# Expert-rank prefix counts in the routed MLP stage: per-tile all-ones matmuls replaced by Vector-engine running sums and a single matmul

A Trainium2 kernel in raw Bass, reviewed for correctness before it was run.

## The reference

~~~python
import numpy as np
import jax
import jax.numpy as jnp
def _softmax(x, axis=-1):
    return jax.nn.softmax(x, axis=axis)
def _gelu(x):
    return jax.nn.gelu(x, approximate=True)
def _silu(x):
    return jax.nn.silu(x)
def _sigmoid(x):
    return jax.nn.sigmoid(x)
def _layernorm(x, axis=-1, eps=1e-05):
    m = jnp.mean(x, axis=axis, keepdims=True)
    v = jnp.var(x, axis=axis, keepdims=True)
    return (x - m) / jnp.sqrt(v + eps)
def _scatter_add(tgt, idx, src, axis=0):
    return tgt.at[idx].add(src)
def _segment_sum(src, seg, n):
    return jax.ops.segment_sum(src, seg, n)
kernel_name = 'mk_vit_tower_d2_tok_img512_r4_bbe458'
def setup_inputs(seed: int=0):
    np.random.seed(seed)
    _w = jnp.asarray
    def _rec_inputs():
        import jax
        import jax.numpy as jnp
        _rk = jax.random.key(seed)
        x = -0.000147625 + 0.999875 * jax.random.normal(jax.random.fold_in(_rk, 1), (128, 3, 224, 224), jnp.float32)
        return x
    x = _rec_inputs()
    def _L0_tok_setup():
        import jax, jax.numpy as jnp
        import numpy as np
        N_PATCHES = 8
        PATCH = 28
        C = 3
        IN_D = C * PATCH * PATCH
        HID = 128
        SEQ = N_PATCHES * N_PATCHES + 1
        def _positional_embedding(seq_len, dim):
            i = np.arange(seq_len)[:, None].astype(np.float32)
            j = np.arange(dim)[None, :].astype(np.float32)
            ang = i / np.power(100000.0, j / dim)
            pe = np.where(j % 2 == 0, np.sin(ang), np.cos(ang))
            return jnp.asarray(pe, dtype=jnp.float32)
        key = jax.random.key(seed)
        k1, k2, k3, k4 = jax.random.split(key, 4)
        B = 64
        X = jax.random.normal(k1, (B, C, 224, 224), dtype=jnp.float32)
        bound = 1.0 / np.sqrt(IN_D)
        W = jax.random.uniform(k2, (HID, IN_D), minval=-bound, maxval=bound, dtype=jnp.float32)
        b = jax.random.uniform(k3, (HID,), minval=-bound, maxval=bound, dtype=jnp.float32)
        class_token = jax.random.uniform(k4, (1, HID), dtype=jnp.float32)
        pos_embed = _positional_embedding(SEQ, HID)
        return {'X': X, 'W': W, 'b': b, 'class_token': class_token, 'pos_embed': pos_embed}
    _L0_tok_all = _L0_tok_setup()
    _L0_tok_in = {k: v for k, v in _L0_tok_all.items() if k in ('W', 'b', 'class_token', 'pos_embed')}
    del _L0_tok_all
    def _L0_attn_setup():
        import jax, jax.numpy as jnp
        import numpy as np
        B, N, DIM = (4, 512, 128)
        H, DH, ORDER, TOPK = (8, 64, 3, 64)
        INNER = H * DH
        SCALE = DH ** (-0.5)
        key = jax.random.key(seed)
        ks = jax.random.split(key, 6)
        x = jax.random.normal(ks[0], (B, N, DIM), dtype=jnp.float32)
        Wqkv = jax.random.normal(ks[1], (DIM, 3 * INNER), dtype=jnp.float32) * DIM ** (-0.5)
        bqkv = jax.random.normal(ks[2], (3 * INNER,), dtype=jnp.float32) * 0.01
        Wout = jax.random.normal(ks[3], (INNER, DIM), dtype=jnp.float32) * INNER ** (-0.5)
        bout = jax.random.normal(ks[4], (DIM,), dtype=jnp.float32) * 0.01
        alphas_raw = jnp.ones((ORDER, H), dtype=jnp.float32) / ORDER
        return {'x': x, 'Wqkv': Wqkv, 'bqkv': bqkv, 'Wout': Wout, 'bout': bout, 'alphas_raw': alphas_raw}
    _L0_attn_all = _L0_attn_setup()
    _L0_attn_in = {k: v for k, v in _L0_attn_all.items() if k in ('Wqkv', 'bqkv', 'Wout', 'bout', 'alphas_raw')}
    del _L0_attn_all
    def _L0_ffn_setup():
        import jax, jax.numpy as jnp
        import numpy as np
        E = 64
        K = 2
        CAP = 128
        H = 128
        FFN = 512
        B, S = (8, 1024)
        key = jax.random.key(seed)
        ks = jax.random.split(key, 6)
        hidden_states = jax.random.normal(ks[0], (B, S, H), dtype=jnp.float32)
        router_w = jax.random.normal(ks[1], (E, H), dtype=jnp.float32) * (0.01 / np.sqrt(H))
        w1 = jax.random.normal(ks[2], (FFN, H), dtype=jnp.float32) * (1.0 / np.sqrt(H))
        b1 = jnp.zeros((FFN,), dtype=jnp.float32)
        w2 = jax.random.normal(ks[3], (H, FFN), dtype=jnp.float32) * (1.0 / np.sqrt(FFN))
        b2 = jnp.zeros((H,), dtype=jnp.float32)
        return {'hidden_states': hidden_states, 'router_w': router_w, 'w1': w1, 'b1': b1, 'w2': w2, 'b2': b2}
    _L0_ffn_all = _L0_ffn_setup()
    _L0_ffn_in = {k: v for k, v in _L0_ffn_all.items() if k in ('router_w', 'w1', 'b1', 'w2', 'b2')}
    del _L0_ffn_all
    def _L1_attn_setup():
        import jax, jax.numpy as jnp
        import numpy as np
        import math
        HEADS = 8
        DIM_HEAD = 64
        key = jax.random.key(seed)
        k1, k2, k3 = jax.random.split(key, 3)
        b, n, dim = (4, 512, 128)
        inner = HEADS * DIM_HEAD
        x = jax.random.normal(k1, (b, n, dim), dtype=jnp.float32)
        W_qkv = jax.random.normal(k2, (dim, 4 * inner), dtype=jnp.float32) * dim ** (-0.5)
        W_out = jax.random.normal(k3, (2 * inner, dim), dtype=jnp.float32) * (2 * inner) ** (-0.5)
        b_out = jnp.zeros((dim,), dtype=jnp.float32)
        return {'x': x, 'W_qkv': W_qkv, 'W_out': W_out, 'b_out': b_out}
    _L1_attn_all = _L1_attn_setup()
    _L1_attn_in = {k: v for k, v in _L1_attn_all.items() if k in ('W_qkv', 'W_out', 'b_out')}
    del _L1_attn_all
    def _L1_ffn_setup():
        import jax, jax.numpy as jnp
        import numpy as np
        B, S, H, E, K = (8, 1024, 128, 8, 2)
        key = jax.random.key(seed)
        ks = jax.random.split(key, 7)
        s_h = 1.0 / np.sqrt(H)
        s_2h = 1.0 / np.sqrt(2 * H)
        return {'x': jax.random.normal(ks[0], (B, S, H), dtype=jnp.float32), 'gate_w': jax.random.uniform(ks[1], (H, E), minval=-s_h, maxval=s_h, dtype=jnp.float32), 'gate_b': jax.random.uniform(ks[2], (E,), minval=-s_h, maxval=s_h, dtype=jnp.float32), 'w1': jax.random.uniform(ks[3], (E, H, 2 * H), minval=-s_h, maxval=s_h, dtype=jnp.float32), 'b1': jax.random.uniform(ks[4], (E, 2 * H), minval=-s_h, maxval=s_h, dtype=jnp.float32), 'w2': jax.random.uniform(ks[5], (E, 2 * H, H), minval=-s_2h, maxval=s_2h, dtype=jnp.float32), 'b2': jax.random.uniform(ks[6], (E, H), minval=-s_2h, maxval=s_2h, dtype=jnp.float32)}
    _L1_ffn_all = _L1_ffn_setup()
    _L1_ffn_in = {k: v for k, v in _L1_ffn_all.items() if k in ('gate_w', 'gate_b', 'w1', 'b1', 'w2', 'b2')}
    del _L1_ffn_all
    return {'x': x, 'L0_tok_W': _L0_tok_in['W'], 'L0_tok_b': _L0_tok_in['b'], 'L0_tok_class_token': _L0_tok_in['class_token'], 'L0_tok_pos_embed': _L0_tok_in['pos_embed'], 'L0_attn_Wqkv': _L0_attn_in['Wqkv'], 'L0_attn_bqkv': _L0_attn_in['bqkv'], 'L0_attn_Wout': _L0_attn_in['Wout'], 'L0_attn_bout': _L0_attn_in['bout'], 'L0_attn_alphas_raw': _L0_attn_in['alphas_raw'], 'L0_ffn_router_w': _L0_ffn_in['router_w'], 'L0_ffn_w1': _L0_ffn_in['w1'], 'L0_ffn_b1': _L0_ffn_in['b1'], 'L0_ffn_w2': _L0_ffn_in['w2'], 'L0_ffn_b2': _L0_ffn_in['b2'], 'L1_attn_W_qkv': _L1_attn_in['W_qkv'], 'L1_attn_W_out': _L1_attn_in['W_out'], 'L1_attn_b_out': _L1_attn_in['b_out'], 'L1_ffn_gate_w': _L1_ffn_in['gate_w'], 'L1_ffn_gate_b': _L1_ffn_in['gate_b'], 'L1_ffn_w1': _L1_ffn_in['w1'], 'L1_ffn_b1': _L1_ffn_in['b1'], 'L1_ffn_w2': _L1_ffn_in['w2'], 'L1_ffn_b2': _L1_ffn_in['b2']}
def reference(x, L0_tok_W, L0_tok_b, L0_tok_class_token, L0_tok_pos_embed, L0_attn_Wqkv, L0_attn_bqkv, L0_attn_Wout, L0_attn_bout, L0_attn_alphas_raw, L0_ffn_router_w, L0_ffn_w1, L0_ffn_b1, L0_ffn_w2, L0_ffn_b2, L1_attn_W_qkv, L1_attn_W_out, L1_attn_b_out, L1_ffn_gate_w, L1_ffn_gate_b, L1_ffn_w1, L1_ffn_b1, L1_ffn_w2, L1_ffn_b2):
    import jax
    import jax.numpy as jnp
    def _L0_tok_ref(X, W, b, class_token, pos_embed):
        import jax, jax.numpy as jnp
        import numpy as np
        N_PATCHES = 8
        PATCH = 28
        C = 3
        IN_D = C * PATCH * PATCH
        HID = 128
        SEQ = N_PATCHES * N_PATCHES + 1
        def _positional_embedding(seq_len, dim):
            i = np.arange(seq_len)[:, None].astype(np.float32)
            j = np.arange(dim)[None, :].astype(np.float32)
            ang = i / np.power(100000.0, j / dim)
            pe = np.where(j % 2 == 0, np.sin(ang), np.cos(ang))
            return jnp.asarray(pe, dtype=jnp.float32)
        B = X.shape[0]
        patches = X.reshape(B, C, N_PATCHES, PATCH, N_PATCHES, PATCH)
        patches = patches.transpose(0, 2, 4, 1, 3, 5).reshape(B, N_PATCHES * N_PATCHES, IN_D)
        tokens = jnp.einsum('bpi,hi->bph', patches, W) + b
        cls = jnp.broadcast_to(class_token[None, :, :], (B, 1, HID))
        tokens = jnp.concatenate([cls, tokens], axis=1)
        return tokens * pos_embed[None, :, :]
    def _L0_attn_ref(x, Wqkv, bqkv, Wout, bout, alphas_raw):
        import jax, jax.numpy as jnp
        import numpy as np
        B, N, DIM = (4, 512, 128)
        H, DH, ORDER, TOPK = (8, 64, 3, 64)
        INNER = H * DH
        SCALE = DH ** (-0.5)
        b, n, _ = x.shape
        qkv = x @ Wqkv + bqkv
        q, k, v = jnp.split(qkv, 3, axis=-1)
        to_heads = lambda t: t.reshape(b, n, H, DH).transpose(0, 2, 1, 3)
        q, k, v = (to_heads(q), to_heads(k), to_heads(v))
        scores = jnp.einsum('bhnd,bhmd->bhnm', q, k) * SCALE
        top_val = jax.lax.top_k(scores, TOPK)[0][..., -1:]
        scores = jnp.where(scores < top_val, -jnp.inf, scores)
        attn = jax.nn.softmax(scores, axis=-1)
        attn32 = attn.astype(jnp.float32)
        v_curr = v.astype(jnp.float32)
        alphas = jax.nn.gelu(alphas_raw.astype(jnp.float32), approximate=False)
        res = jnp.zeros_like(v_curr)
        for i in range(ORDER):
            v_curr = attn32 @ v_curr
            res = res + alphas[i].reshape(1, H, 1, 1) * v_curr
        out = res.astype(x.dtype).transpose(0, 2, 1, 3).reshape(b, n, INNER)
        return out @ Wout + bout
    def _L0_ffn_ref(hidden_states, router_w, w1, b1, w2, b2):
        import jax, jax.numpy as jnp
        import numpy as np
        E = 64
        K = 2
        CAP = 128
        H = 128
        FFN = 512
        B, S = (8, 1024)
        orig_shape = hidden_states.shape
        x = hidden_states.reshape(-1, orig_shape[-1])
        T = x.shape[0]
        N = T * K
        logits = jnp.einsum('th,eh->te', x, router_w)
        probs_full = jax.nn.softmax(logits, axis=-1)
        probs, idx = jax.lax.top_k(probs_full, K)
        flat_e = idx.reshape(-1)
        flat_p = probs.reshape(-1)
        order = jnp.argsort(flat_e, stable=True)
        sorted_e = flat_e[order]
        counts = jnp.zeros((E,), jnp.int32).at[flat_e].add(1)
        offsets = jnp.concatenate([jnp.zeros((1,), jnp.int32), jnp.cumsum(counts)[:-1]])
        pos = jnp.arange(N, dtype=jnp.int32) - offsets[sorted_e]
        keep = pos < CAP
        slot = sorted_e * CAP + jnp.minimum(pos, CAP - 1)
        dest = jnp.where(keep, slot, E * CAP)
        tok = order // K
        buf = jnp.zeros((E * CAP + 1, x.shape[-1]), x.dtype).at[dest].set(x[tok])
        buf = buf[:-1]
        h = jax.nn.gelu(jnp.einsum('nh,fh->nf', buf, w1) + b1, approximate=False)
        y = jnp.einsum('nf,hf->nh', h, w2) + b2
        gate = jnp.where(keep, flat_p[order], 0.0)
        contrib = y[jnp.minimum(slot, E * CAP - 1)] * gate[:, None]
        out = jnp.zeros_like(x).at[tok].add(contrib)
        return out.reshape(orig_shape)
    def _L1_attn_ref(x, W_qkv, W_out, b_out):
        import jax, jax.numpy as jnp
        import numpy as np
        import math
        HEADS = 8
        DIM_HEAD = 64
        b, n, d = x.shape
        h, dh = (HEADS, DIM_HEAD)
        scale = dh ** (-0.5)
        qkvt = x @ W_qkv
        q, k, v, t = jnp.split(qkvt, 4, axis=-1)
        def to_heads(z):
            return z.reshape(b, n, h, dh).transpose(0, 2, 1, 3)
        q, k, v, t = map(to_heads, (q, k, v, t))
        dots = jnp.einsum('bhid,bhjd->bhij', q, k) * scale
        attn1 = jax.nn.softmax(dots, axis=-1)
        out1 = jnp.einsum('bhij,bhjd->bhid', attn1, v)
        pos = jnp.arange(1, n + 1, dtype=x.dtype)
        tg = jnp.abs(pos[None, :] - pos[:, None])
        attn2 = jnp.exp(-tg / jnp.asarray(math.e, dtype=x.dtype))
        attn2 = attn2 / attn2.sum(-1)
        out2 = jnp.einsum('ij,bhjd->bhid', attn2, t)
        out = jnp.concatenate([out1, out2], axis=-1)
        out = out.transpose(0, 2, 1, 3).reshape(b, n, 2 * h * dh)
        return out @ W_out + b_out
    def _L1_ffn_ref(x, gate_w, gate_b, w1, b1, w2, b2):
        import jax, jax.numpy as jnp
        import numpy as np
        B, S, H, E, K = (8, 1024, 128, 8, 2)
        logits = jnp.einsum('bsh,he->bse', x, gate_w) + gate_b
        topk_vals, topk_idx = jax.lax.top_k(logits, K)
        topk_weights = jax.nn.softmax(topk_vals, axis=-1)
        mask = jax.nn.one_hot(topk_idx, E, dtype=topk_weights.dtype)
        weights = jnp.einsum('bske,bsk->bse', mask, topk_weights)
        h = jax.nn.relu(jnp.einsum('bsh,ehf->bsef', x, w1) + b1)
        expert_out = jnp.einsum('bsef,efh->bseh', h, w2) + b2
        return jnp.einsum('bseh,bse->bsh', expert_out, weights)
    h = _L0_tok_ref(x, L0_tok_W, L0_tok_b, L0_tok_class_token, L0_tok_pos_embed)
    h = h + _L0_attn_ref(_layernorm(h, axis=-1), L0_attn_Wqkv, L0_attn_bqkv, L0_attn_Wout, L0_attn_bout, L0_attn_alphas_raw)
    h = h + _L0_ffn_ref(_layernorm(h, axis=-1), L0_ffn_router_w, L0_ffn_w1, L0_ffn_b1, L0_ffn_w2, L0_ffn_b2)
    h = h + _L1_attn_ref(_layernorm(h, axis=-1), L1_attn_W_qkv, L1_attn_W_out, L1_attn_b_out)
    h = h + _L1_ffn_ref(_layernorm(h, axis=-1), L1_ffn_gate_w, L1_ffn_gate_b, L1_ffn_w1, L1_ffn_b1, L1_ffn_w2, L1_ffn_b2)
    return h
_drawn_inputs = setup_inputs
def setup_inputs(seed=0):
    import zlib
    import numpy as np
    out = dict(_drawn_inputs(seed))
    spreads = {'L0_attn_alphas_raw': (0.3333333432674408, 0.2),
     'L0_ffn_b1': (0.0, 0.422),
     'L0_ffn_b2': (0.0, 0.362),
     'L1_attn_b_out': (0.0, 0.1)}
    factors = {}
    for name, (base, spread) in spreads.items():
        noise = np.random.default_rng([zlib.crc32(name.encode()), seed]).standard_normal(out[name].shape)
        drawn = base * np.exp(spread * noise) if base else spread * noise
        out[name] = jnp.asarray(drawn.astype(out[name].dtype))
    for name, factor in factors.items():
        out[name] = (out[name] * factor).astype(out[name].dtype)
    return out
~~~

## The kernel before

This version passed the check below.

Parts that the change does not touch are left out, as marked.

~~~python
import concourse.bass as bass
from concourse import mybir
from contextlib import ExitStack
FP32 = mybir.dt.float32
U32 = mybir.dt.uint32
BF16 = mybir.dt.bfloat16
ALU = mybir.AluOpType
ACT = mybir.ActivationFunctionType
AX = mybir.AxisListType
P = 128
D = 128
GRID = 8
PATCHES = GRID * GRID
SEQ = PATCHES + 1
PATCH = 28
IN_D = 3 * PATCH * PATCH
KT = IN_D // P
KR = IN_D - KT * P
H, DH = 8, 64
INNER = H * DH
CH = INNER // P
SCALE = DH ** -0.5
ORDER = 3
E0, E1 = 64, 8
CAPACITY = 128
F0, F1 = 512, 256
EPS = 1e-5
REGION = 66 * 128
BANK = 512
CHUNK_IMAGES = 8
ROW = 2 * D + 4
spent = []
def stage_scope(nc):
    ctx = ExitStack()
    def sb(name, shape, dt=FP32):
        return ctx.enter_context(nc.sbuf_tensor(name, shape, dt))
    def sem(name):
        spent.append(ctx.enter_context(nc.semaphore(name)))
# ... lines 39 to 45 left out
def patch_embed(nc, images, x_main, x_tail, h, xn, ps, w_src, w_tok, b_tok, pos, cls, own_loads, later_loads, consts):
# ... lines 47 to 50 left out
    HK = KT // 2
    TRI = 3
    SETS = HK // TRI
    RING = 9
    RT = 5
    COPIES = 11
    lo, hi = slice(0, half), slice(half, P)
    ctx, sb, sem = stage_scope(nc)
    with ctx:
# ... lines 60 to 116 left out
        def _(pe):
# ... lines 118 to 141 left out
            def seven_products(p, k):
# ... lines 143 to 155 left out
                if k == 0 and p == 1:
                    pe.wait_ge(sums_done, 5 * SETS)
                pe.wait_ge(t_done[0], t)
                pe.wait_ge(t_done[1], t)
# ... lines 160 to 237 left out
        def _(dve):
            hv = h[:, :].rearrange("p (b t) -> p b t", t=SEQ)
            def weight_sums(j):
# ... lines 241 to 243 left out
                w11, w21, w12, w22 = w_tok[:, k1, lo], w_tok[:, k1, hi], w_tok[:, k2, lo], w_tok[:, k2, hi]
                nc.vector.tensor_tensor(sums[:, 0, k1, :], w21, w22, ALU.add).then_inc(sums_done, 1)
                nc.vector.tensor_tensor(sums[:, 2, k1, :], w11, w21, ALU.subtract).then_inc(sums_done, 1)
                nc.vector.tensor_scalar(sums[:, 4, k1, :], w22, -1.0, None, ALU.mult).then_inc(sums_done, 1)
                dve.wait_ge(sums_done, 5 * j + 1)
                nc.vector.tensor_tensor(sums[:, 1, k1, :], sums[:, 0, k1, :], w11, ALU.subtract).then_inc(sums_done, 1)
                dve.wait_ge(sums_done, 5 * j + 4)
                nc.vector.tensor_tensor(sums[:, 3, k1, :], w12, sums[:, 1, k1, :], ALU.subtract).then_inc(sums_done, 1)
            def fourth_term(m):
                dve.wait_ge(t_done[1], m - HK + 1)
# ... lines 254 to 304 left out
            for j in range(SETS):
                weight_sums(j)
            dve.wait_ge(sums_done, 5 * SETS)
            dve.wait_ge(own_loaded, 16 * len(own_loads))
            nc.vector.tensor_scalar(hv[:, :, 0], pos[:, 0:1].to_broadcast([P, images]), cls[:, 0:1],
# ... lines 310 to 330 left out
class Router:
    T = 5
# ... lines 333 to 349 left out
def layer_norm(nc, tag, tokens, h, xn, ps, center_w, mean_w, spread_w, loads=(), fold=None, stale=(), router=None):
    n = 208
    Q = 4
    QP = P // Q
# ... lines 354 to 356 left out
    SX = 4
    ctx, sb, sem = stage_scope(nc)
    with ctx:
# ... lines 360 to 488 left out
        def _(dve):
# ... lines 490 to 509 left out
            for g in range(groups + 2 + extra):
# ... lines 511 to 516 left out
                if fold and g == groups:
# ... lines 518 to 521 left out
                    else:
                        nc.vector.tensor_tensor(wv_t[:, :, :], turned, fold.scale.unsqueeze(2).to_broadcast([P, CH, D]),
                                                ALU.mult).then_inc(wvt_sb, 1)
            if fold:
# ... lines 526 to 530 left out
class Routing:
    BATCH = 4
    PAIRS = E1 * (E1 - 1) // 2
    ROW = 2 * D + 4
    NAME, W_LO, W_HI, SPARE = range(2 * D, 2 * D + 4)
    WB = 2 * F1 + 2
    def __init__(self, tokens, region, gate, gate_b, b2, center_w, expert_ids, before, all_ones,
                 table, pad_i, part_i, spare):
        self.tokens, self.region, self.gate, self.gate_b, self.b2 = tokens, region, gate, gate_b, b2
        self.center_w, self.expert_ids = center_w, expert_ids
        self.before, self.all_ones = before, all_ones
        self.table, self.pad_i, self.part_i = table, pad_i, part_i
        self.spare = spare
# ... lines 544 to 555 left out
LEAD = 3
def paced(eng, pairs, depth, step, unroll=4):
    lead = LEAD
    groups = pairs // unroll
    assert groups * unroll == pairs and lead < groups
    def fixed(g):
        for j in range(unroll):
# ... lines 563 to 565 left out
    with eng.Fori(lead, groups) as g:
        for j in range(unroll):
            step(Pace(g, unroll, j, False, pairs))
    for g in range(groups, -(-(pairs + depth) // unroll)):
        fixed(g)
# ... lines 571 to 573 left out
def attention(nc, tag, images, h, xn, ps, ident, w_qkv, w_out, w_out_sw, b_out, b_q, b_k, w_cls, alphas,
              w_dist, dist, dist_pair, mean_w, route=None, blocks=None):
    masked = alphas is not None
    pairs, quads = images // 2, images // 4
    assert pairs % 4 == 0
    lag_r = 6 if masked else 4
    depth = 8 if masked else 6
    QUAD = 4 * SEQ
    QH = 32
    SUM = 264
    ctx, sb, sem = stage_scope(nc)
    with ctx:
# ... lines 586 to 613 left out
        if route:
            TM, PAIRS, NAME, W_LO, W_HI = route.most, route.PAIRS, route.NAME, route.W_LO, route.W_HI
            LAST = route.batches - 1
# ... lines 617 to 693 left out
        if route:
            consts, diag_clear, diag_in = sem("consts_m"), sem("diag_clear_m"), sem("diag_in_m")
            gate_ps, gate_sb = sem("gate_ps_m"), sem("gate_sb_m")
            turned_ps, fifth_ps, rank_ps = sem("turned_ps_m"), sem("fifth_ps_m"), sem("rank_ps_m")
            wtt_ps, b2_ps = sem("wT_ps_m"), sem("b2_ps_m")
            turned_sb, ranks_sb, wtt_sb, b2_sb = sem("turned_sb_m"), sem("ranks_sb_m"), sem("wT_sb_m"), sem("b2_sb_m")
# ... lines 700 to 712 left out
        QK_BANK, R_BANK, T_BANK, V_BANK, C_BANK = (((6, 4, 5, 7), (4, 5), 2, 7, 7) if masked else
                                                   ((4, 5, 4, 5), (2, 3), 3, 6, 2))
        O_BANK, O_COL = (6, 0) if masked else (7, D)
        W_BANK = 7
# ... lines 717 to 730 left out
        def over_keys(t, n=SEQ):
            return t.unsqueeze(3).to_broadcast([P, 2, CH, n])
        def columns(t, even):
            return t.rearrange("p b c k -> p (b c) k")[:, 0:2 * CH + 1] if even else t[:, :, 0:CH]
# ... lines 735 to 738 left out
        RANK_COL = 2 * (D + E1)
        PER_LOOP = 2 * 18
        WHOLE = 1.5 * 2 ** 23
# ... lines 742 to 769 left out
        def _(pool):
# ... lines 771 to 811 left out
            def by_alpha(n):
                return alphas[:, :, n].unsqueeze(1).unsqueeze(3).to_broadcast([P, 2, CH, DH])
            def add_cls(t):
                quad = t.h - (4 if masked else 3)
                hq = h[:, bass.ds(quad * QUAD, QUAD)].rearrange("p (i t) -> p i t", t=SEQ)
                if masked:
                    sl = (t.j // 2) % 2
                    upto(pool, o_added, quad + 1, quads)
                    nc.gpsimd.tensor_tensor(hq, hq, z[:, sl, :].unsqueeze(2).to_broadcast([P, 4, SEQ]), ALU.add)\
                        .then_inc(h_done, 1)
                else:
                    sl = (t.j // 2) % 2
                    four = slice(None), bass.ds(quad * 4, 4)
                    nc.gpsimd.tensor_tensor(extra[:, sl, 0],
                                            u_dist[four].unsqueeze(2).to_broadcast([P, 4, SEQ]),
                                            s_row[:, :].unsqueeze(1).to_broadcast([P, 4, SEQ]), ALU.mult)\
                        .then_inc(extra_done, 1)
                    upto(pool, extra_done, 2 * quad + 1, 2 * quads)
                    nc.gpsimd.tensor_tensor(extra[:, sl, 1], extra[:, sl, 0],
                                            u_cls[four].unsqueeze(2).to_broadcast([P, 4, SEQ]), ALU.add)\
                        .then_inc(extra_done, 1)
                    upto(pool, extra_done, 2 * quad + 2, 2 * quads)
                    upto(pool, o_added, quad + 1, quads)
                    nc.gpsimd.tensor_tensor(hq, hq, extra[:, sl, 1], ALU.add).then_inc(h_done, 1)
            def step(t):
                if t.has(1):
# ... lines 838 to 841 left out
                    nc.gpsimd.tensor_tensor(xs[:, (t.j - 1) % 4, :].rearrange("p (i t) -> p i t", i=2),
                                            x[:, :, 1:SEQ], x[:, :, 0:1].to_broadcast([P, 2, PATCHES]),
                                            ALU.subtract).then_inc(xs_copied, 1)
                if masked and t.has(5):
# ... lines 846 to 868 left out
                if t.has(2):
# ... lines 870 to 881 left out
                    if t.even:
                        last = nc.gpsimd.tensor_tensor(prob[:, sl, H, :], kept_of(t)[:, 0, CH, 1:SEQ],
                                                       inv[:, 0, CH:CH + 1].to_broadcast([P, PATCHES]), ALU.mult)
                    last.then_inc(norm_done, 1)
                if route and t.j % 4 == 1:
# ... lines 887 to 897 left out
        def _(act):
# ... lines 899 to 976 left out
            def copy_turned(t, half):
# ... lines 978 to 982 left out
                if half:
                    upto(act, rank_ps, k, route.batches)
                nc.scalar.activation(
                    turned[:, par, 2 * half:2 * half + 2, :],
# ... lines 987 to 993 left out
            def copy_ranks(t):
# ... lines 995 to 997 left out
                n = route.size(k) + 1
                upto(act, rank_ps, k + 1, route.batches)
                upto(act, carry_done, k, route.batches)
                nc.scalar.activation(ranks[:, 0:n, :], ranks_at(n), ACT.Copy).then_inc(ranks_sb, 1)
# ... lines 1002 to 1114 left out
        def _(dve):
# ... lines 1116 to 1125 left out
            def probs_out(t):
# ... lines 1127 to 1132 left out
                if masked:
                    upto(dve, tc_sb, t.h - (1 if t.even else 0), quads)
                    nc.vector.tensor_tensor(out[:, :, 1:SEQ], src, out[:, :, 0:1].to_broadcast([P, 2 * CH, PATCHES]),
                                            ALU.subtract).then_inc(t_sb, 1)
                else:
# ... lines 1138 to 1164 left out
            def ids(first, n, shape, axes, table):
                t = table[:, first:first + n]
                for a in axes:
                    t = t.unsqueeze(a)
                return t.to_broadcast(shape)
            def measure_rows(t, half):
                if (at := batch(t, 2)) is None:
# ... lines 1172 to 1192 left out
            def find_best(t):
# ... lines 1194 to 1198 left out
                nc.vector.tensor_tensor(logit[:, 0:n], turned[:, par, 0:n, D:D + E1], rstd[:, par, 0:n].unsqueeze(2)
                                        .to_broadcast([P, n, E1]), ALU.mult).then_inc(scaled_done, 1)
                nc.vector.scalar_tensor_tensor(out=shift[:, par, 0:n], in0=moments[:, par, 0:n, 0], scalar=-1.0,
                                               in1=rstd[:, par, 0:n], op0=ALU.mult, op1=ALU.mult)\
                    .then_inc(shift_done, 1)
                upto(dve, scaled_done, k + 1, route.batches)
                c = chained(nc.vector.tensor_tensor(logit[:, 0:n], logit[:, 0:n], route.gate_b.unsqueeze(1)
                                                    .to_broadcast([P, n, E1]), ALU.add))
                after(t, c)
                dve.sem_inc(dve_waited)
# ... lines 1209 to 1215 left out
            def choose(t):
# ... lines 1217 to 1238 left out
                nc.vector.tensor_tensor(chosen[:, par, 0:n], ids(0, PAIRS, [P, n, PAIRS], (1,), pair_codes),
                                        code[:, 0:n].unsqueeze(2).to_broadcast([P, n, PAIRS]),
                                        ALU.is_equal).then_inc(chosen_done, 1)
            def weigh_choices(t):
# ... lines 1243 to 1248 left out
                each = chained(nc.vector.tensor_tensor(eq[:, 0:n], ids(0, E1, [P, n, 2, E1], (1, 1), route.expert_ids),
                                                       idf[:, 0:n].unsqueeze(3).to_broadcast([P, n, 2, E1]),
                                                       ALU.is_equal))
                after(t, second_w)
                gapped = chained(nc.vector.tensor_tensor(diff[:, 0:n], w01[:, 0:n, 0], w01[:, 0:n, 1], ALU.subtract))
                after(t, each)
                weighed = chained(nc.vector.tensor_tensor(wk[:, 0:n], eq[:, 0:n], w01[:, 0:n].unsqueeze(3)
                                                          .to_broadcast([P, n, 2, E1]), ALU.mult))
                after(t, gapped)
                scaled = chained(nc.vector.tensor_tensor(diff_low[:, 0:n], diff[:, 0:n], first_low[:, 0:n], ALU.mult))
# ... lines 1259 to 1267 left out
            def seat(t):
# ... lines 1269 to 1274 left out
                placed = chained(nc.vector.tensor_tensor(place[:, 0:n], ranks[:, 0:n, :], carry[:, :].unsqueeze(1)
                                                         .to_broadcast([P, n, PAIRS]), ALU.add))
                after(t, placed)
                nc.vector.tensor_tensor(carry[:, :], ranks[:, n, :], carry[:, :], ALU.add).then_inc(carry_done, 1)
# ... lines 1279 to 1284 left out
            def find_blocks():
# ... lines 1286 to 1297 left out
                settle()
                chained(nc.vector.tensor_tensor(terms[:, :, :], full[:, :].unsqueeze(1).to_broadcast([P, PAIRS, PAIRS]),
                                                not_after[:, :, :], ALU.mult))
                settle()
# ... lines 1302 to 1332 left out
            if route:
                nc.vector.memset(rows[:, :, :, route.SPARE], 0.0)
                nc.vector.memset(chosen[:, :, route.BATCH:TM + 1], 0.0)
                chained(nc.vector.tensor_tensor(not_after[:, :, :], route.expert_ids[:, 0:PAIRS].unsqueeze(2)
                                                .to_broadcast([P, PAIRS, PAIRS]),
                                                ids(0, PAIRS, [P, PAIRS, PAIRS], (1,), route.expert_ids), ALU.is_ge))
                chained(nc.vector.tensor_scalar(starts[:, :], route.expert_ids[:, 1:E1 - 1], -0.5, E1 - 0.5,
# ... lines 1340 to 1343 left out
            def step(t):
                if route and not t.fixed and t.j == 0:
                    loop[0] = done[0]
                if route and t.fixed and t.g == pairs // unroll and t.j == 0:
                    assert done[0] - loop[0] == PER_LOOP
                    done[0] += PER_LOOP * (pairs // unroll - LEAD - 1)
                add_out(t)
# ... lines 1351 to 1417 left out
        def _(pe):
# ... lines 1419 to 1499 left out
            def products(t):
# ... lines 1501 to 1528 left out
                for c in range(CH):
# ... lines 1530 to 1534 left out
                    for i in range(2):
                        if t.has(5):
                            order(1, i, c)
                        if t.has(6):
                            crossed(dsum, i, c, 1, False)
            def project_v(t):
                if not t.has(2):
# ... lines 1542 to 1597 left out
            def project_out(t):
# ... lines 1599 to 1615 left out
                for i, w in enumerate((w_out, w_out_sw) if not masked else ()):
                    for c in range(CH):
                        last = nc.tensor.matmul(ps[:, O_BANK, O_COL + i * half:O_COL + (i + 1) * half], w[:, c, :],
                                                res_t[:, sl, c, i].rearrange("p n t -> p (n t)"),
                                                start=(c == 0 and i == 0), stop=False)
                if not masked:
                    for n in range(2):
                        last = nc.tensor.matmul(
                            ps[:, O_BANK, O_COL:O_COL + QUAD].rearrange("p (i n t) -> p i n t", i=2, n=2)[:, :, n, :],
                            wv[:, (t.j - 5 + n) % 4, :], dist_pair[:, :, :], start=False, stop=(n == 1))
                last.then_inc(o_ps, 1)
            def bank_empty(t):
# ... lines 1628 to 1658 left out
            def rank_rows(t):
# ... lines 1660 to 1664 left out
                upto(pe, chosen_done, k + 1, route.batches)
                nc.tensor.matmul(ranks_at(n + 1), route.before, chosen[:, par, 0:n + 1], start=True, stop=False)
                for i in range(n):
                    last = nc.tensor.matmul(ranks_at(n + 1)[:, i + 1:n + 1], route.all_ones,
                                            chosen[:, par, i:i + 1].to_broadcast([P, n - i, PAIRS]),
                                            start=False, stop=(i == n - 1))
                last.then_inc(rank_ps, 1)
            def turn_weights(t):
                if (at := batch(t, 3)) is None:
# ... lines 1674 to 1680 left out
            def last_rows(t):
# ... lines 1682 to 1687 left out
                for i in range(n + 1):
                    first = (k * route.BATCH + i) * P
                    nc.tensor.matmul(four[:, i, :] if i < n else fifth, h[:, first:first + P], ident[:, :],
                                     start=True, stop=False)
            def weigh_biases(t):
                if (at := batch(t, 3)) is None:
# ... lines 1694 to 1702 left out
                else:
                    for i in range(n + 1):
                        last = nc.tensor.matmul(four[:, i, :] if i < n else fifth, wtt[0:rows, :],
                                                b2_diag[0:rows, i * D:(i + 1) * D], start=False, stop=True)
                        if i < n:
                            last.then_inc(b2_ps, 1)
# ... lines 1709 to 1722 left out
            def attend(t):
                scores(t)
                if masked:
                    project_v(t)
                    products(t)
                    transpose_cls(t)
                    for i in range(4):
                        project_qk(t, i)
                    transpose_probs(t)
                else:
                    last_product(t)
                    project_v(t)
                    transpose_cls(t)
                    project_qk(t, 0)
                    project_qk(t, 1)
                    project_dist(t)
                    transpose_probs(t)
                    project_qk(t, 2)
                    project_qk(t, 3)
                project_out(t)
            unrolled(pairs, whole_depth, step)
            if route:
                pe.wait_ge(cols_done, 1)
                for c in range(3):
                    last = nc.tensor.transpose(ps[0:1, 4, c * P:(c + 1) * P], cols[:, c:c + 1], ident[:, :])
                last.then_inc(table_ps, 1)
                blocks.tensor(pe)
        stage_block.close()
def routed_mlp(nc, tokens, h, xn, ps, routed, expert_ids, before, all_ones, ident, w1, b1, w2, b2):
    T = routed.T
    GN = T * P
    G = tokens // GN
    assert G * GN == tokens
    n = GN // 2
    C = F0 // P
    L = T * E0
    ctx, sb, sem = stage_scope(nc)
    with ctx:
        logit, prob, top = routed.logit, routed.prob, routed.top
        idx = sb("index8_r", [P, 2, T, 8], U32)
        idf = sb("index_r", [P, 2, T, 2])
        total = sb("prob_sum_r", [P, 2, T])
        inv = sb("inv_sum_r", [P, 2, T])
        first = sb("first_choice", [P, 2, T, E0])
        second = sb("second_choice", [P, 2, T, E0])
        both = sb("both_choices", [P, 2, T + 1, E0], BF16)
        count = sb("count_before", [P, 2, T, E0])
        carry = sb("count_carry", [P, E0])
        kept = sb("kept_choice", [P, 2, T, E0])
        terms = sb("gate_terms", [P, 2, T, E0])
        gsum = sb("gate_sum", [P, 2, T])
        gate = sb("gate_r", [P, 2, T])
        gate_w = sb("gate_wide", [P, 2, T, P])
        gate_all = sb("gate_all_r", [P, 2, GN])
        g1 = sb("gelu_out", [P, 2, C, n])
        y = sb("mlp_gated", [P, 2, n])
        idx_done, idf_done = sem("idx_done_r"), sem("idf_done_r")
        choice_done, both_done = sem("choice_done_r"), sem("both_done_r")
        rank_ps, carry_set, carry_done = sem("rank_ps_r"), sem("carry_set_r"), sem("carry_done_r")
        count_done, kept_done, terms_done = sem("count_done_r"), sem("kept_done_r"), sem("terms_r")
        sum_done, total_done = sem("gate_sum_r_s"), sem("total_done_r")
        inv_done, gate_done, wide_done = sem("inv_done_r"), sem("gate_done_r"), sem("wide_done_r")
        bc_ps, bc_done = sem("gate_ps_r"), sem("gate_all_done_r")
        up_ps, g_done = sem("up_ps"), sem("gelu_done")
        y_ps, y_done, h_done = sem("down_ps"), sem("gated"), sem("h_added")
        block = ctx.enter_context(nc.Block())
        PARTS = ((0, 3), (3, T))
        def since(eng, sm, value):
            if value > 0:
                eng.wait_ge(sm, value)
        places = ps[:, 1, 0:L + E0].rearrange("p (t e) -> p t e", e=E0)
        def each_expert(t):
            return t.unsqueeze(2).to_broadcast([P, T, E0])
        def each_tile(t):
            return t.unsqueeze(1).to_broadcast([P, T, E0])
        def half(t, i):
            return t[:, i * n:(i + 1) * n]
        @block.tensor
        def _(pe):
            def ranks(g):
                pe.wait_ge(both_done, g + 1)
                since(pe, carry_done, g)
                nc.tensor.matmul(places[:, :, :], before[:, :], both[:, g % 2, :, :], start=True, stop=False)
                for i in range(T):
                    last = nc.tensor.matmul(places[:, i + 1:T + 1, :], all_ones[:, :],
                                            both[:, g % 2, i:i + 1, :].to_broadcast([P, T - i, E0]),
                                            start=False, stop=(i == T - 1))
                last.then_inc(rank_ps, 1)
            def spread_gate(g):
                pe.wait_ge(wide_done, g + 1)
                since(pe, bc_done, 2 * g)
                for k, (t0, t1) in enumerate(PARTS):
                    for t in range(t0, t1):
                        last = nc.tensor.transpose(ps[:, 2 + k, (t - t0) * P:(t - t0 + 1) * P],
                                                   gate_w[:, g % 2, t, :], ident[:, :])
                    last.then_inc(bc_ps, 1)
            def up(i, c):
                since(pe, g_done, C * i + c - 1)
                nc.tensor.matmul(ps[:, 4 + c % 2, 0:n], w1[:, c * P:(c + 1) * P], half(xn, i),
                                 start=True, stop=True).then_inc(up_ps, 1)
            def down(i, c):
                pe.wait_ge(g_done, C * i + c + 1)
                if c == 0:
                    since(pe, y_done, i - 1)
                last = nc.tensor.matmul(ps[:, 6 + i % 2, 0:n], w2[:, c, :], g1[:, i % 2, c, :],
                                        start=(c == 0), stop=(c == C - 1))
                if c == C - 1:
                    last.then_inc(y_ps, 1)
            for g in range(G):
                for i in (2 * g, 2 * g + 1):
                    for c in range(C):
                        up(i, c)
                        if i:
                            down(i - 1, c)
                        if i % 2 == 0 and c == 2:
                            ranks(g)
                        if i % 2 == 1 and c == 2:
                            spread_gate(g)
            for c in range(C):
                down(2 * G - 1, c)
        @block.scalar
        def _(act):
            def gelu(i, c):
                act.wait_ge(up_ps, C * i + c + 1)
                if c == 0:
                    since(act, y_ps, i - 1)
                nc.scalar.activation(g1[:, i % 2, c, :], ps[:, 4 + c % 2, 0:n], ACT.Gelu,
                                     bias=b1[:, c:c + 1]).then_inc(g_done, 1)
            def copy_gate(g):
                since(act, y_done, 2 * g - 2)
                for k, (t0, t1) in enumerate(PARTS):
                    act.wait_ge(bc_ps, 2 * g + k + 1)
                    nc.scalar.activation(gate_all[:, g % 2, t0 * P:t1 * P], ps[:, 2 + k, 0:(t1 - t0) * P],
                                         ACT.Copy).then_inc(bc_done, 1)
            for g in range(G):
                for i in (2 * g, 2 * g + 1):
                    for c in range(C):
                        gelu(i, c)
                copy_gate(g)
        @block.vector
        def _(dve):
            nc.vector.memset(carry[:, :], 0.0).then_inc(carry_set, 1)
            nc.vector.memset(both[:, :, T, :], 0.0)
            def choose(g):
                sl = g % 2
                for t in range(T):
                    last = nc.vector.max_index(idx[:, sl, t, :], top[:, g, t, :], logit[:, g, t, :])
                last.then_inc(idx_done, 1)
                dve.wait_ge(idx_done, g + 1)
                nc.vector.tensor_copy(idf[:, sl], idx[:, sl, :, 0:2]).then_inc(idf_done, 1)
                dve.wait_ge(idf_done, g + 1)
                for k, out in enumerate((first, second)):
                    nc.vector.tensor_tensor(out[:, sl], each_tile(expert_ids[:, :]),
                                            each_expert(idf[:, sl, :, k]), ALU.is_equal).then_inc(choice_done, 1)
                dve.wait_ge(choice_done, 2 * g + 2)
                since(dve, rank_ps, g - 1)
                nc.vector.tensor_tensor(both[:, sl, 0:T], first[:, sl], second[:, sl], ALU.add).then_inc(both_done, 1)
            def weigh(g):
                sl = g % 2
                nc.vector.tensor_reduce(total[:, sl], prob[:, g], AX.X, ALU.add).then_inc(total_done, 1)
                dve.wait_ge(rank_ps, g + 1)
                if g == 0:
                    dve.wait_ge(carry_set, 1)
                since(dve, carry_done, g)
                nc.vector.tensor_tensor(count[:, sl], places[:, 0:T, :], each_tile(carry[:, :]),
                                        ALU.add).then_inc(count_done, 1)
                dve.wait_ge(count_done, g + 1)
                nc.vector.tensor_tensor(carry[:, :], places[:, T, :], carry[:, :], ALU.add).then_inc(carry_done, 1)
                nc.vector.scalar_tensor_tensor(out=kept[:, sl], in0=count[:, sl], scalar=float(CAPACITY),
                                               in1=both[:, sl, 0:T], op0=ALU.is_lt, op1=ALU.mult).then_inc(kept_done, 1)
                dve.wait_ge(kept_done, g + 1)
                nc.vector.tensor_tensor(terms[:, sl], kept[:, sl], prob[:, g], ALU.mult).then_inc(terms_done, 1)
                dve.wait_ge(total_done, g + 1)
                nc.vector.reciprocal(inv[:, sl], total[:, sl]).then_inc(inv_done, 1)
                dve.wait_ge(terms_done, g + 1)
                nc.vector.tensor_reduce(gsum[:, sl], terms[:, sl], AX.X, ALU.add).then_inc(sum_done, 1)
                dve.wait_ge(sum_done, g + 1)
                dve.wait_ge(inv_done, g + 1)
                nc.vector.tensor_tensor(gate[:, sl], gsum[:, sl], inv[:, sl], ALU.mult).then_inc(gate_done, 1)
                dve.wait_ge(gate_done, g + 1)
                since(dve, bc_ps, 2 * g - 2)
                nc.vector.tensor_copy(gate_w[:, sl], gate[:, sl].unsqueeze(2).to_broadcast([P, T, P]))\
                    .then_inc(wide_done, 1)
            def gated(i):
                g = i // 2
                dve.wait_ge(y_ps, i + 1)
                dve.wait_ge(bc_done, 2 * g + 2)
                since(dve, h_done, i - 1)
                nc.vector.scalar_tensor_tensor(out=y[:, i % 2, :], in0=ps[:, 6 + i % 2, 0:n], scalar=b2[:, 0:1],
                                               in1=half(gate_all[:, g % 2, :], i % 2),
                                               op0=ALU.add, op1=ALU.mult).then_inc(y_done, 1)
            choose(0)
            for g in range(G):
                if g:
                    gated(2 * g - 2)
                weigh(g)
                if g:
                    gated(2 * g - 1)
                if g + 1 < G:
                    choose(g + 1)
            gated(2 * G - 2)
            gated(2 * G - 1)
        @block.gpsimd
# ... lines 1926 to 1929 left out
class PairBlocks:
    RB, RY, RW = 12, 4, 4
    PAIRS = E1 * (E1 - 1) // 2
    WB = 2 * F1 + 2
    NAME, W_LO, W_HI, SPARE = range(2 * D, ROW)
    def __init__(self, tokens, w_all, out, rows_at, steps_at):
# ... lines 1936 to 1943 left out
        RB, RY, RW = self.RB, self.RY, self.RW
# ... lines 1945 to 2020 left out
    def gpsimd(self, pool):
        nc, blk, ys, RB, RY = self.nc, self.blk, self.ys, self.RB, self.RY
        for s in range(self.count):
            pool.wait_ge(self.y_done, s + 1)
            nc.gpsimd.indirect_dma_start(
                self.out[:, :],
                bass.IndirectOffsetOnAxis(ap=blk[:, s % RB, self.NAME:self.NAME + 1].bitcast(mybir.dt.int32), axis=0),
                ys[:, s % RY, :], None, bounds_check=self.tokens - 1, oob_is_err=False)\
                .then_inc(self.stored[s % RY], 16)
    def tensor(self, pe):
# ... lines 2031 to 2096 left out
    def vector(self, dve):
        nc, ps, hid, wb, blk, half_y, ys = self.nc, self.ps, self.hid, self.wb, self.blk, self.half_y, self.ys
        RB, RY, RW, WB, W_LO, W_HI = self.RB, self.RY, self.RW, self.WB, self.W_LO, self.W_HI
# ... lines 2100 to 2139 left out
def vit_tower(nc, A, images, out):
# ... lines 2141 to 2143 left out
    with ctx:
        ps = ctx.enter_context(nc.psum_tensor("ps", [P, 8, BANK], FP32))
        S = {}
        def place(names):
            loads = []
            for name in names:
                ap, shape = A[name]
                S[name] = ctx.enter_context(nc.sbuf_tensor(f"s_{name}", shape,
                                                           BF16 if name in ("before", "all_ones") else FP32))
                loads.append((S[name][tuple(slice(None) for _ in shape)], ap))
            return loads
        h = ctx.enter_context(nc.sbuf_tensor("h", [P, tokens], FP32))
        assert tokens + P <= REGION
        region = nc.dram_tensor("pair_rows", (E1 * (E1 - 1) // 2 * REGION + P, ROW), FP32, kind="Internal").ap()
        xn = ctx.enter_context(nc.sbuf_tensor("xn", [P, tokens], FP32))
        mean_w = ctx.enter_context(nc.sbuf_tensor("mean_w", [P, P], FP32))
        center_w = ctx.enter_context(nc.sbuf_tensor("center_w", [P, P], FP32))
        spread_w = ctx.enter_context(nc.sbuf_tensor("spread_w", [P, P], FP32))
        alphas_raw = ctx.enter_context(nc.sbuf_tensor("alphas_raw", [SEQ, ORDER, H], FP32))
        alphas = ctx.enter_context(nc.sbuf_tensor("alphas", [P, CH, ORDER], FP32))
        w_cls = ctx.enter_context(nc.sbuf_tensor("w_cls", [P, D], FP32))
        dist_pair = ctx.enter_context(nc.sbuf_tensor("dist_pair", [P, 2, SEQ], FP32))
        b_out0 = ctx.enter_context(nc.sbuf_tensor("b_out0", [P, 1], FP32))
        neg_b_q = ctx.enter_context(nc.sbuf_tensor("neg_b_q", [P, CH], FP32))
        asum = ctx.enter_context(nc.sbuf_tensor("alpha_sum", [P, CH], FP32))
        abv = ctx.enter_context(nc.sbuf_tensor("alpha_bv", [P, CH], FP32))
        first_loads = place([n for n in A if n.startswith("a0_") and n != "a0_alphas"] + ["ident"])
        first_loads += [(alphas_raw[:, :, :], A["a0_alphas"][0])]
        def swapped(name):
            ap, shape = A[name]
            S[name + "_sw"] = ctx.enter_context(nc.sbuf_tensor(f"s_{name}_sw", shape, FP32))
            return [(S[name + "_sw"][0:DH, :, :], ap[DH:P]), (S[name + "_sw"][DH:P, :, :], ap[0:DH])]
        first_loads += swapped("a0_wout")
        with ExitStack() as patch_scope:
            own_loads = []
            for name in ("w_tok", "b_tok", "pos", "cls"):
                ap, shape = A[name]
                S[name] = patch_scope.enter_context(nc.sbuf_tensor(f"s_{name}", shape, FP32))
# ... lines 2182 to 2195 left out
        rest = place([n for n in A if n.startswith(("f0_", "a1_", "f1_")) and n not in merged + ("f0_router",)]
                     + ["dist", "expert_ids", "before", "all_ones"])
        S["f1_all"] = ctx.enter_context(nc.sbuf_tensor("s_f1_all", [P, E1, 2 * F1 + 2], FP32))
        rest += [(S["f1_all"][:, :, 0:F1], A["f1_w1"][0].rearrange("p (e f) -> p e f", f=F1)),
# ... lines 2200 to 2203 left out
        w_dist = ctx.enter_context(nc.sbuf_tensor("w_dist", [P, D], FP32))
        stale = list(spent)
        spent.clear()
        with ExitStack() as router_scope:
            groups, T = tokens // (Router.T * P), Router.T
            logit, prob, top = (router_scope.enter_context(nc.sbuf_tensor(name, [P, groups, T, size], FP32))
                                for name, size in (("logits_r", E0), ("prob_r", E0), ("top8_r", 8)))
            routed = Router(tokens, *router_load, logit, prob, top)
            layer_norm(nc, "f0", tokens, h, xn, ps, center_w, mean_w, spread_w, rest, stale=stale, router=routed)
            routed_mlp(nc, tokens, h, xn, ps, routed, S["expert_ids"], S["before"], S["all_ones"], S["ident"],
                       S["f0_w1"], S["f0_b1"], S["f0_w2"], S["f0_b2"])
        second_fold = Fold(S["ident"], S["a1_wqkv"][:, 2 * INNER:3 * INNER], None, S["a1_wout"], w_cls,
# ... lines 2216 to 2218 left out
        table = ctx.enter_context(nc.sbuf_tensor("block_table_m", [1, 3, P], mybir.dt.int32))
        pad_i = ctx.enter_context(nc.sbuf_tensor("pad_place_m", [P, Routing.PAIRS], mybir.dt.int32))
        part_i = ctx.enter_context(nc.sbuf_tensor("part_row_m", [P, Routing.PAIRS], mybir.dt.int32))
        route = Routing(tokens, region, S["f1_gate"][:, :], S["f1_gate_b"][:, :], A["f1_b2"][0], center_w[:, :],
                        S["expert_ids"], S["before"][:, :], S["all_ones"][:, :], table, pad_i, part_i,
                        S["a0_wqkv"])
        blocks = PairBlocks(tokens, S["f1_all"], out, xn, h)
        attention(nc, "a1", images, h, xn, ps, S["ident"], S["a1_wqkv"], S["a1_wout"], S["a1_wout_sw"],
                  S["a1_bout"], None, None, w_cls, None, w_dist, S["dist"], dist_pair, mean_w, route, blocks)
def kernel(x, L0_tok_W, L0_tok_b, L0_tok_class_token, L0_tok_pos_embed, L0_attn_Wqkv, L0_attn_bqkv,
# ... lines 2229 to 2258 left out
    data = {
# ... lines 2260 to 2291 left out
        "expert_ids": np.tile(np.arange(E0, dtype=np.float32), (P, 1)),
        "before": (rank[:, None] < rank[None, :]).astype(ml_dtypes.bfloat16),
        "all_ones": np.ones((P, P), ml_dtypes.bfloat16),
    }
    nc = bacc.Bacc("TRN2", target_bir_lowering=False, num_devices=1)
    arrays, A = {}, {}
    for name, v in data.items():
        v = np.ascontiguousarray(v)
        arrays[f"in_{name}"] = v
        ap = nc.dram_tensor(f"in_{name}", v.shape, mybir.dt.from_np(v.dtype), kind="ExternalInput").ap()
        A[name] = (ap, list(v.shape))
    out = nc.dram_tensor("out", (images * SEQ, D), FP32, kind="ExternalOutput").ap()
# ... lines 2304 to 2307 left out
~~~

## The change

The rank step adds, to each of five token tiles, the expert counts of all earlier tiles in the group. It did this with five all-ones matmuls over broadcast slices. The new version builds the inclusive running sums of the five choice tiles on the Vector engine in bf16, with two shifted adds over zero-padded buffers and one fix-up add for the last tile. One all-ones matmul then accumulates the sums onto the `before` product, which takes work off TensorE.

~~~diff
--- before.py
+++ after.py
@@ -1764,9 +1764,13 @@
         total = sb("prob_sum_r", [P, 2, T])
         inv = sb("inv_sum_r", [P, 2, T])
         first = sb("first_choice", [P, 2, T, E0])
         second = sb("second_choice", [P, 2, T, E0])
-        both = sb("both_choices", [P, 2, T + 1, E0], BF16)
+        both_z = sb("both_choices", [P, 2, T + 2, E0], BF16)
+        both = both_z[:, :, 1:T + 2, :]
+        two_sum = sb("two_tile_sums", [P, T + 2, E0], BF16)
+        tile_sum = sb("tile_sums", [P, 2, T, E0], BF16)
+        assert T == 5
         count = sb("count_before", [P, 2, T, E0])
         carry = sb("count_carry", [P, E0])
         kept = sb("kept_choice", [P, 2, T, E0])
         terms = sb("gate_terms", [P, 2, T, E0])
@@ -1777,8 +1781,10 @@
         g1 = sb("gelu_out", [P, 2, C, n])
         y = sb("mlp_gated", [P, 2, n])
         idx_done, idf_done = sem("idx_done_r"), sem("idf_done_r")
         choice_done, both_done = sem("choice_done_r"), sem("both_done_r")
+        two_done, four_done, sums_done = sem("two_sum_r"), sem("four_sum_r"), sem("tile_sums_r")
+        zeros_done = sem("choice_zeros_r")
         rank_ps, carry_set, carry_done = sem("rank_ps_r"), sem("carry_set_r"), sem("carry_done_r")
         count_done, kept_done, terms_done = sem("count_done_r"), sem("kept_done_r"), sem("terms_r")
         sum_done, total_done = sem("gate_sum_r_s"), sem("total_done_r")
         inv_done, gate_done, wide_done = sem("inv_done_r"), sem("gate_done_r"), sem("wide_done_r")
@@ -1799,16 +1805,13 @@
             return t[:, i * n:(i + 1) * n]
         @block.tensor
         def _(pe):
             def ranks(g):
-                pe.wait_ge(both_done, g + 1)
+                pe.wait_ge(sums_done, g + 1)
                 since(pe, carry_done, g)
                 nc.tensor.matmul(places[:, :, :], before[:, :], both[:, g % 2, :, :], start=True, stop=False)
-                for i in range(T):
-                    last = nc.tensor.matmul(places[:, i + 1:T + 1, :], all_ones[:, :],
-                                            both[:, g % 2, i:i + 1, :].to_broadcast([P, T - i, E0]),
-                                            start=False, stop=(i == T - 1))
-                last.then_inc(rank_ps, 1)
+                nc.tensor.matmul(places[:, 1:T + 1, :], all_ones[:, :], tile_sum[:, g % 2, :, :],
+                                 start=False, stop=True).then_inc(rank_ps, 1)
             def spread_gate(g):
                 pe.wait_ge(wide_done, g + 1)
                 since(pe, bc_done, 2 * g)
                 for k, (t0, t1) in enumerate(PARTS):
@@ -1861,9 +1864,11 @@
                 copy_gate(g)
         @block.vector
         def _(dve):
             nc.vector.memset(carry[:, :], 0.0).then_inc(carry_set, 1)
-            nc.vector.memset(both[:, :, T, :], 0.0)
+            nc.vector.memset(both_z[:, :, 0, :], 0.0)
+            nc.vector.memset(two_sum[:, 0:2, :], 0.0)
+            nc.vector.memset(both_z[:, :, T + 1, :], 0.0).then_inc(zeros_done, 1)
             def choose(g):
                 sl = g % 2
                 for t in range(T):
                     last = nc.vector.max_index(idx[:, sl, t, :], top[:, g, t, :], logit[:, g, t, :])
@@ -1876,8 +1881,19 @@
                                             each_expert(idf[:, sl, :, k]), ALU.is_equal).then_inc(choice_done, 1)
                 dve.wait_ge(choice_done, 2 * g + 2)
                 since(dve, rank_ps, g - 1)
                 nc.vector.tensor_tensor(both[:, sl, 0:T], first[:, sl], second[:, sl], ALU.add).then_inc(both_done, 1)
+                if g == 0:
+                    dve.wait_ge(zeros_done, 1)
+                dve.wait_ge(both_done, g + 1)
+                nc.vector.tensor_tensor(two_sum[:, 2:T + 2], both_z[:, sl, 1:T + 1], both_z[:, sl, 0:T], ALU.add)\
+                    .then_inc(two_done, 1)
+                dve.wait_ge(two_done, g + 1)
+                nc.vector.tensor_tensor(tile_sum[:, sl], two_sum[:, 2:T + 2], two_sum[:, 0:T], ALU.add)\
+                    .then_inc(four_done, 1)
+                dve.wait_ge(four_done, g + 1)
+                nc.vector.tensor_tensor(tile_sum[:, sl, T - 1], tile_sum[:, sl, T - 1], both_z[:, sl, 1], ALU.add)\
+                    .then_inc(sums_done, 1)
             def weigh(g):
                 sl = g % 2
                 nc.vector.tensor_reduce(total[:, sl], prob[:, g], AX.X, ALU.add).then_inc(total_done, 1)
                 dve.wait_ge(rank_ps, g + 1)
~~~

## The check

The check is the build for the chip, then a run in the instruction-level simulator with its race detector on. The run must end, and the outputs must be finite and agree with the reference within bounds. The ways it can end:

A. it passes
B. a data race: two accesses to the same memory (SBUF, PSUM or DRAM) that nothing orders, a PSUM bank conflict among them
C. a semaphore race: a wait that different increments can meet, or an increment or clear that is not ordered with a wait and can change what the wait sees
D. deadlock or hang: instructions wait on each other for ever, whether the build finds the cycle, the simulator stops, or the run times out
E. NaN or inf turns up in an output or on the way
F. wrong values: finite, but they differ from the reference by more than the check allows
G. a read of memory that was never written or still holds another tile's data, or an access out of bounds
H. the build refuses the kernel: no space, an operand or instruction that the hardware rules do not allow, or a check of the builder such as low-precision accumulation
I. the chip stops the program with an error

## The review, before the run

**Prefix arithmetic (the riskiest part).** Write b_k for tile k, stored at `both_z` slot k+1.
- `two_sum[:, 2:T + 2]` = slots 1..5 + slots 0..4, so two_sum[k+2] = b_k + b_(k-1). Slot 0 supplies zero for b_(-1).
- `tile_sum[:, sl]` = two_sum[2..6] + two_sum[0..4].
  - k=0: b0 + 0.
  - k=1: b1 + b0 + 0.
  - k=2: b2 + b1 + b0.
  - k=3: b3 + b2 + b1 + b0.
  - k=4: b4 + b3 + b2 + b1.
- The last add puts `both_z[:, sl, 1]` = b0 onto k=4. Every entry is now the inclusive sum, and `assert T == 5` pins this.
- The matmul writes `places[:, 1:T + 1, :]`, so place t receives tile_sum[t-1], the sum over i < t. Place T receives the group total, which `carry` needs. This matches the old loop.

**Numerics.** Entries are integers no larger than 5, exact in bf16. Products accumulate in fp32. The old code already wrote a bf16 `tensor_tensor` add into `both`, so the builder accepts that form.

**Unwritten memory.** Slot 0 and slot T+1 of both halves and `two_sum[:, 0:2]` are memset. `zeros_done` sits on the third memset and is awaited at `g == 0` before the first shifted read. The first two memsets rely on in-order completion on one engine. The passing code relies on the same thing: only the last `max_index` increments `idx_done`, and the old `both` pad memset had no increment at all. TensorE reads `both` as slots 1..6, all written.

**Read-after-write on VectorE.** The Trainium skill's VectorE page warns that consecutive DVE instructions do not make a same-engine read-after-write safe. Each step here has its own wait: `both_done` g+1, `two_done` g+1, `four_done` g+1. Each semaphore rises once per `choose(g)`, so the counts match.

**TensorE read.** `pe.wait_ge(sums_done, g + 1)` replaces the wait on `both_done`. `sums_done` comes at the end of the waited chain, so it covers `both`, the zero pads and `tile_sum`.

**Buffer reuse.**
- `tile_sum` and `both` have two halves. `since(dve, rank_ps, g - 1)` means ranks(0..g-2) have finished before either half is rewritten. `rank_ps` still rises once per group.
- VectorE never waits on `sums_done` directly. The final add's read of `both_z` and write of `tile_sum` are ordered before trip g+2 through `sums_done`, then TensorE, then `rank_ps`.
- `two_sum` has one buffer. Its reader finished at the `four_done` wait before the next trip writes it.
- The in-place add on `tile_sum[:, sl, T - 1]` uses identical input and output addresses.

**PSUM.** The first matmul has `start=True` over 384 columns of bank 1. The second has `start=False` over columns 64..383, so it accumulates where the bits are set. Column block 0 gets no `stop`, as before. `since(pe, carry_done, g)` still protects the bank from the VectorE readers.

**Deadlock.** `choose(g+1)` still follows `weigh(g)`, and TensorE reaches `ranks(g+1)` with the same prior needs. The new waits concern only earlier VectorE work, so no cycle appears.

**Shapes and rules.** All adds are [P, 5, 64] or [P, 64] and start at partition 0. Both matmul operands are bf16. Slicing the view `both` again follows forms used elsewhere, such as `ranks_at(n + 1)[:, i + 1:n + 1]`.

**Resources, the least certain place.** SBUF grows by 256 + 896 + 1280 = 2432 bytes per partition. A rough sum for this stage is about 119 KB persistent, 35 KB router and 38 KB local, so about 195 KB after the change. That is below the roughly 208 KiB usable on trn2. Four more semaphores are taken; the stage then holds 26 of its own. How freed semaphores are reused across stages depends on omitted code (`spent`, `stale`), so a small doubt remains there.

Chances: A 92%, B 1.5%, C 1.5%, D 1%, E 0.5%, F 1%, G 0.5%, H 1.5%, I 0.5%.

Forecast: A

## The result

The version passed the check. It also gave the right result on a Trainium2 chip.

## Which parts matter

Each of these was run through the same check:

- the change without its part at lines 1803 to 1810 (from `pe.wait_ge(both_done, g + 1)`) of the kernel before: passed the check
- the change without its part at lines 1865 to 1865 (from `nc.vector.memset(both[:, :, T, :], 0.0)`) of the kernel before: deadlocked ("DeadlockException: Deadlock detected! / simulate(): machine quiescent with 59 timeline(s) still parked — deadlock: /   core 0 I-12451: parked on DeviceAcquire { device: Engine { engine: PE, component: WAIT_STAGE }, role: OTHER, parts: DeviceParts { mask: 65535, mode: 0 } }")
- the change without its part at lines 1880 to 1880 (from `def weigh(g):`) of the kernel before: deadlocked ("DeadlockException: Deadlock detected! / simulate(): machine quiescent with 59 timeline(s) still parked — deadlock: /   core 0 I-12451: parked on DeviceAcquire { device: Engine { engine: PE, component: WAIT_STAGE }, role: OTHER, parts: DeviceParts { mask: 65535, mode: 0 } }")

## Why

**Prefix sums.** With b_k stored in slot k+1 of `both_z`, the first add gives two_sum[k+2] = b_k + b_(k-1). The second add, `two_sum[:, 2:T + 2], two_sum[:, 0:T]`, covers up to four tiles, so only k = 4 lacks a term, and that term is b0. The third add supplies it from `both_z[:, sl, 1]`.

The matmul writes `places[:, 1:T + 1, :]`, so place t receives the sum over earlier tiles, and place T receives the group total that `carry` reads. With the third add dropped and its increment moved to the second add, place T alone would lack tile 0, and the carry would be wrong in later groups (not run). The entries are tiny integers, which bf16 holds exactly.

The run that keeps the old five-matmul `ranks` beside the new Vector work also passed. So the view `both = both_z[:, :, 1:T + 2, :]` serves the old reader too, and the two forms of `ranks` are interchangeable under the check.

**Zero pads.** In code order, the memset `both_z[:, :, T + 1, :]` with `.then_inc(zeros_done, 1)` comes first, and `dve.wait_ge(zeros_done, 1)` follows inside `choose(0)`. With the memset part left out, nothing increments `zeros_done`. VectorE stops in `choose(0)` and TensorE never gets `sums_done` 1. That run deadlocked.

Leaving out only the zeroing while keeping the increment would let the shifted adds read bytes that this stage never wrote (not run). The first two memsets carry no increment of their own. They rely on VectorE finishing them before the third, and the race detector accepted this.

**The chain on VectorE.** The Trainium skill's "VectorE: DVE Perf Modes" says that a same-engine read directly after a write can be stale. Each add here therefore waits for its predecessor: `both_done`, `two_done` and `four_done`, all at g + 1, each raised once per trip. Dropping one of these waits would remove that ordering (not run).

**VectorE to TensorE.** In the order of the calls, `choose(g)` raises `sums_done` on VectorE, `ranks(g)` waits on it on TensorE, and `weigh(g)` on VectorE then waits for `rank_ps`. With the adds left out, `sums_done` stays 0, so TensorE cannot finish `ranks(0)` and VectorE stops in `weigh(0)`. That run deadlocked. The tool names a PE wait stage in both deadlocks, which fits, but the line does not name the semaphore. Keeping the new matmul on the old `both_done` wait would leave `tile_sum` unordered (not run).

**Reuse.** `since(dve, rank_ps, g - 1)` keeps trip g from rewriting halves that `ranks(g - 2)` reads. The single `two_sum` is free again at the `four_done` wait, since the third add does not read it.

**PSUM.** The first matmul has `start=True` over 384 columns. The second has `start=False` over columns 64 to 383 and so adds to it. The Trainium skill's "PSUM — Partial Sum Buffer" describes this rule. A `start=True` on the second would overwrite the `before` product in columns 64 to 383 (not run).

The evidence does not show which individual waits are strictly needed. The exact SBUF total is also not shown, although the build accepted it.

## On a chip

The version also gave the right result on a Trainium2 chip, so what stays open is timing that this run may not have met. One such case is the two memsets without an increment, which rest on VectorE finishing them in order before the counted one. The VectorE page cited above reports stale reads on trn2 between consecutive Vector instructions with no semaphore, and reports that one intervening Vector instruction removed them; here the counted memset and the earlier instructions of `choose(0)`, several of them behind waits, lie between. The code's waits cover every other step of the new chain, and nothing shown measures the margin for the two memsets.

## The review in hindsight

The review forecast A and was right. Two steps decided it. The first was writing out all five sums, k = 0 to 4, and matching them to `places[:, 1:T + 1, :]`. The second was following `sums_done`, TensorE, then `rank_ps` to close the reuse of `both` and `tile_sum` at trip g+2.

Its deadlock check was sound: the new Vector waits depend only on earlier Vector work. The two left-out runs agree from the other side, because each removes an increment that the review had counted. The run with the old `ranks` supports its remark on slicing the view `both` again.

One small flaw is real. "A rough sum for this stage is about 119 KB persistent, 35 KB router and 38 KB local" gives totals without their terms. The local part and the growth of 2432 bytes can be recomputed from the printed shapes. Part of the persistent total lies in lines left out, so it could only be an estimate, and the review did call it rough.

## What to carry to other kernels

When a reduction moves from TensorE to a chain of Vector adds, write out every output element of the chain and match it to the slice the matmul writes, including the last slot that feeds a carry. Give each dependent step of such a Vector chain a completion wait or an explicit drain before it, and check that the consumer waits on the last step of that chain. Check that every new wait has its increment: here, leaving out the part that held the `zeros_done` increment, or the part that held the `sums_done` increment, deadlocked the program.
